# A change to a kernel

A Trainium2 kernel in Tile for eight cores. Each change is traced through the code before it is run; then its result is given, and at the end why.

## The inputs

From the reference program:

~~~python
kernel_name = 'mk_xattn_ffn_d1_seqx_r2_aa3513'
~~~

The reference program's inputs, by name, type and shape, before any split over the cores:

~~~text
x: bfloat16 [8, 512, 512]
ctx_1024: bfloat16 [8, 77, 512]
L0_xattn_Wq: bfloat16 [512, 512]
L0_xattn_bq: bfloat16 [512]
L0_xattn_Wk: bfloat16 [512, 512]
L0_xattn_bk: bfloat16 [512]
L0_xattn_Wv: bfloat16 [512, 512]
L0_xattn_bv: bfloat16 [512]
L0_xattn_Wo: bfloat16 [512, 512]
L0_xattn_bo: bfloat16 [512]
L0_ffn_ln1_weight: bfloat16 [512]
L0_ffn_ln1_bias: bfloat16 [512]
L0_ffn_ln2_weight: bfloat16 [512]
L0_ffn_ln2_bias: bfloat16 [512]
L0_ffn_qkv_weight: bfloat16 [768, 512]
L0_ffn_proj_weight: bfloat16 [512, 512]
L0_ffn_router_weight: bfloat16 [512, 8]
L0_ffn_moe_w1: bfloat16 [8, 512, 1024]
L0_ffn_moe_w2: bfloat16 [8, 1024, 512]
~~~

## The kernel

This version passes the check below. Parts that the changes do not touch are left out, as marked.

~~~python
import math
import concourse.bass as bass
from concourse import mybir
from concourse.masks import make_identity
from concourse.replica_groups import get_dma_mask_from_physical, logical_to_physical_core_id
AF = mybir.ActivationFunctionType
OP = mybir.AluOpType
F32 = mybir.dt.float32
BF = mybir.dt.bfloat16
F16 = mybir.dt.float16
I32 = mybir.dt.int32
U32 = mybir.dt.uint32
ET = mybir.EngineType
AX = mybir.AxisListType
GROUP = [list(range(8))]
EPS = 1e-5
CAP = 1280.0
NEG = -1.0e30
SCALE = 1.0 / (32.0 ** 0.5)
HALF = 256
RLO, RHI = 1.0e-33, 1.0e25
def input_shard_spec():
    return {}
def kernel(tc, ins, outs):
    nc = tc.nc
    out = outs[0]
    V, S, G, PE = nc.vector, nc.scalar, nc.gpsimd, nc.tensor
# ... lines 28 to 201 left out
    with (
        tc.sbuf_pool(name="const", bufs=1) as cp,
        tc.sbuf_pool(name="wts", bufs=1) as wp,
        tc.sbuf_pool(name="keep", bufs=1) as kp,
        tc.psum_pool(name="ps", bufs=1) as pp,
    ):
        nbank = [0]
        def bank(dtype=F32, n=512, i=None):
            if i is None:
                nbank[0] = (nbank[0] + 1) % 8
                i = nbank[0]
            return pp.tile([128, n], dtype, name=f"b{i}")
        ident = cp.tile([128, 128], BF, name="ident")
        make_identity(nc, ident[:])
        ones = cp.tile([128, 128], BF, name="ones")
        V.memset(ones[:], 1.0)
        tri = cp.tile([128, 128], BF, name="tri")
        V.memset(tri[:], 1.0)
        mhalf = cp.tile([128, 4], F32, name="mhalf")
        V.memset(mhalf[:], -0.5)
        mall = cp.tile([77, 8, 3, 4], BF, name="mall")
        V.memset(mall[:], 1.0)
        fall = cp.tile([128, 8, 8], F32, name="fall")
        V.memset(fall[:], 1.0)
        rows = kp.tile([24, 128], BF, name="rows")
        xt = kp.tile([128, 4, 512], BF, name="xt")
        resid = kp.tile([128, 4, 512], F32, name="resid")
        x1 = kp.tile([128, 4, 512], F32, name="x1")
        hid = kp.tile([128, 4, 512], F32, name="hid")
        mvc = kp.tile([128, 4, 2], F32, name="mvc")
        rc = kp.tile([128, 4], F32, name="rc")
        rwl = kp.tile([128, 4, 8], BF, name="rwl")
        rwb = kp.tile([128, 8], F32, name="rwb")
        euler = kp.tile([128, 4, 1], F32, name="euler")
        V.memset(euler[:], math.e)
        z = kp.tile([128, 4, 512], BF, name="z")
        vecs = kp.tile([128, 24], F32, name="vecs")
        rw = kp.tile([128, 4, 8], BF, name="rw")
        lg = kp.tile([128, 4, 8], F32, name="lg")
        m8 = kp.tile([128, 4, 8], F32, name="m8")
        ix8 = kp.tile([128, 4, 8], U32, name="ix8")
        flag = kp.tile([1, 1], I32, name="flag")
        fcnt = kp.tile([128, 1], BF, name="fcnt")
        fall8 = kp.tile([128, 1], BF, name="fall8")
        def warm(n, i):
            b = bank(i=i)
            for _ in range(n):
                PE.matmul(b[:], ident[:], ones[:].unsqueeze(1).to_broadcast([128, 4, 128]), start=True, stop=True)
        with tc.sbuf_pool(name="A", bufs=1) as ap_, tc.manual_schedule(engines={ET.PE, ET.DVE, ET.Activation, ET.Pool, ET.SP}):
            a1_cm = tc.sbuf_pool(name="A1", bufs=1)
            a1 = a1_cm.__enter__()
            ctx = a1.tile([77, 512], BF, name="ctx")
            wk = a1.tile([128, 4, 512], BF, name="wA")
            wv = ap_.tile([128, 4, 512], BF, name="wB")
            wq = a1.tile([128, 4, 512], BF, name="wq")
            bvb = ap_.tile([128, 512], BF, name="bvb")
            bob = ap_.tile([128, 512], BF, name="bob")
            qkvr = a1.tile([128, 6, 512], BF, name="qkvr")
            def wview(n):
                return ins[n].rearrange("(k p) d -> p k d", p=128)
# ... lines 262 to 267 left out
            nc.sync.dma_start(wk[:], wview("L0_xattn_Wk"))
            nc.sync.dma_start(ctx[:], ins["ctx_1024"][bass.ds(pid, 1), :, :].rearrange("a k d -> (a k) d"))
            nc.sync.dma_start(xt[:], x_rows[:, bass.ds(pid * 4, 4), :])
            nc.sync.dma_start(wv[:], wview("L0_xattn_Wv"))
            nc.sync.dma_start(wq[:], wview("L0_xattn_Wq"))
            for g in range(4):
                nc.sync.dma_start(qkvr[32 * g : 32 * g + 32, :, :], qv[g])
            KW = 4 * 77
            kva = a1.tile([128, 8, KW + 528], BF, name="kva")
            cc_cm = tc.collective(replica_groups=GROUP, shared_outs=[kva[:]], sems=1)
            cc = cc_cm.__enter__()
            kvm = a1.tile([128, KW + 528], BF, name="kvm")
# ... lines 280 to 283 left out
            maskX = cp.tile([77, 12], BF, name="maskX")
            pid_p = G.partition_id()
            G.tensor_copy(maskX[:], mall[:, bass.ds(pid_p, 1), :, :].rearrange("p a b c -> p (a b c)"))
            pi = cp.tile([128, 1], I32, name="pi")
            G.iota(pi[:], pattern=[[0, 1]], base=0, channel_multiplier=1)
            cs = a1.tile([128, 8, 16], F32, name="cs")
            G.iota(cs[:], pattern=[[1, 8], [0, 16]], base=16, channel_multiplier=0, allow_small_or_imprecise_dtypes=True)
            cil = a1.tile([128, 8, 16], F32, name="cil")
            G.iota(cil[:], pattern=[[0, 8], [1, 16]], base=0, channel_multiplier=0, allow_small_or_imprecise_dtypes=True)
            brow = ap_.tile([128, 768], BF, name="brow")
# ... lines 294 to 299 left out
            ctxT = a1.tile([128, 4, 77], BF, name="ctxT")
            b = bank(BF, 1024, i=1)
            for k in range(4):
                PE.transpose(b[:, k * 128 : k * 128 + 77], ctx[:, k * 128 : k * 128 + 128], ident[0:77, 0:77])
            S.copy(ctxT[:], b[:, 0:512].rearrange("p (k c) -> p k c", k=4)[:, :, 0:77])
            b = bank(i=2)
            for m in range(4):
                for k in range(4):
                    PE.matmul(b[:, m * 77 : m * 77 + 77], wk[:, k, m * 128 : m * 128 + 128], ctxT[:, k, :], start=(k == 0), stop=(k == 3))
            mva = ap_.tile([128, 4, 2], F32, name="mva")
            ra = ap_.tile([128, 4], F32, name="ra")
            def xstats(t):
                st = ap_.tile([128, 6], F32, name=f"sta{t}")
                V.bn_stats(st[:], xt[:, t, :])
                V.bn_aggr(mva[:, t, :], st[:])
                if t == 3:
                    V.tensor_scalar(ra[:], mva[:, :, 1], EPS, None, op0=OP.add)
                    G.tensor_tensor(ra[:], ra[:], mhalf[:], op=OP.pow)
            def xnorm(t):
                xn = a1.tile([128, 512], BF, name=f"xn{t}")
                V.tensor_scalar(xn[:], xt[:, t, :], mva[:, t, 0:1], ra[:, t : t + 1], op0=OP.subtract, op1=OP.mult)
                return xn
# ... lines 322 to 339 left out
            wo = ap_.tile([128, 4, 512], BF, name="wB")
            prr = a1.tile([128, 4, 512], BF, name="wA")
# ... lines 342 to 345 left out
            def fetch(e):
                a = w1s[e] = wp.tile([128, 4, 1024], BF, name=f"w1{e % 6}")
                nc.sync.dma_start(a[:], ins["L0_ffn_moe_w1"][e].rearrange("(k p) f -> p k f", p=128))
                c = w2s[e] = wp.tile([128, 8, 512], BF, name=f"w2{e % 6}")
                nc.sync.dma_start(c[:], ins["L0_ffn_moe_w2"][e].rearrange("(k p) f -> p k f", p=128))
            for e in range(6):
                fetch(e)
            xnT = a1.tile([128, 4, 128, 4], BF, name="xnT")
            for t in range(4):
                xn = xn0 if t == 0 else xnorm(t)
                b = bank(BF, 1024, i=4 + t)
                for k in range(4):
                    PE.transpose(b[:, k * 128 : k * 128 + 128], xn[:, k * 128 : k * 128 + 128], ident[:])
                S.copy(xnT[:, :, :, t], b[:, 0:512].rearrange("p (k c) -> p k c", k=4))
            QT = a1.tile([128, 4, 512], BF, name="QT")
            WT = ap_.tile([128, 4, 6, 128], BF, name="WT")
            WTu = a1.tile([128, 4, 6, 128], BF, name="WTu")
            l1bc = ap_.tile([128, 4], BF, name="l1bc")
# ... lines 364 to 367 left out
            iota1 = cp.tile([128, HALF], F16, name="iota1")
            G.iota(iota1[:], pattern=[[1, HALF]], base=1, channel_multiplier=0, allow_small_or_imprecise_dtypes=True)
            iota512 = cp.tile([128, 512], F16, name="iota512")
            G.iota(iota512[:], pattern=[[1, 512]], base=0, channel_multiplier=0, allow_small_or_imprecise_dtypes=True)
            iota8 = cp.tile([128, 8], F32, name="iota8")
            G.iota(iota8[:], pattern=[[1, 8]], base=0, channel_multiplier=0, allow_small_or_imprecise_dtypes=True)
            G.affine_select(fall[:], fall[:], pattern=[[1, 8], [-1, 8]], compare_op=OP.is_gt, fill=0.0, base=0, channel_multiplier=0)
            less = cp.tile([128, 8], F32, name="less")
            G.tensor_copy(less[:], fall[:, bass.ds(pid_p, 1), :].rearrange("p a b -> p (a b)"))
            pf = cp.tile([128, 1], F32, name="pf")
            maskL = ap_.tile([128, 128], BF, name="maskL")
            maskR = ap_.tile([128, 128], BF, name="maskR")
            def masks():
                pr = cp.tile([128, 1], I32, name="pr")
                V.tensor_scalar(pr[:], pi[:], 31, None, op0=OP.bitwise_and)
                prf = cp.tile([128, 2], F32, name="prf")
# ... lines 384 to 386 left out
                lt = a1.tile([128, 128], F32, name="lt")
# ... lines 388 to 395 left out
            aoT = ap_.tile([128, 4, 512], BF, name="aoT")
            rall = ap_.tile([128, 8, 16], F32, name="rall")
            PT = ap_.tile([128, 4, 512], BF, name="PT")
            env = {}
            def copy(eng, o, i):
                (S.copy if eng == "S" else V.tensor_copy)(o, i)
            def scaled(eng, o, i, w):
                if eng == "S":
                    S.activation(o, i, AF.Copy, scale=w)
                else:
                    V.tensor_scalar(o, i, w, None, op0=OP.mult)
            def keep_warm(b, n):
                for _ in range(n):
                    PE.matmul(b, ident[:], ones[:].unsqueeze(1).to_broadcast([128, 4, 128]), start=True, stop=True)
            def transposes(o, src, n=4):
                for k in range(n):
                    PE.transpose(o[:, k * 128 : k * 128 + 128], src(k), ident[:])
# ... lines 413 to 426 left out
            def f32banks(key, bs, w):
                env[key] = [bank(i=i) for i in bs]
                keep_warm(env[key][0][:], w)
                return env[key]
            def bfbank(key, bs, w):
                env[key] = bank(BF, 1024, i=bs[0])
                if w:
                    keep_warm(env[key][:].bitcast(F32), w)
                return env[key]
            def ptile(sp):
                if ("p", sp) not in env:
                    env["p", sp] = (a1.tile([128, 6, 512], BF, name="qkvr") if sp % 2 else a1.tile([128, 4, 512], BF, name="wq"))[0:77, 0:4, :]
                return env["p", sp]
            def x_step(op, ix, eng, bs, w):
                m = int(ix) if ix else 0
                if op == "q":
                    (b,) = f32banks(("q", m), bs, w)
                    for k in range(4):
                        PE.matmul(b[:], wq[:, k, m * 128 : m * 128 + 128], xnT[:, k, :, :].rearrange("p c t -> p (c t)"), start=(k == 0), stop=(k == 3))
                elif op == "qe":
                    b = env["q", m][0]
                    if eng == "V":
                        V.tensor_scalar(QT[:, m, :], b[:], bq[:, m : m + 1], None, op0=OP.add)
                    else:
                        S.activation(QT[:, m, :], b[:], AF.Identity, bias=bq[:, m : m + 1])
                elif op == "wt":
                    transposes(bfbank(("wt", m), bs, w), lambda c: qkvr[:, c, m * 128 : m * 128 + 128], 6)
                elif op == "wu":
                    copy(eng, WTu[:, m, :, :].rearrange("p c d -> p (c d)"), env["wt", m][:, 0:768])
                elif op == "ws":
                    scaled(eng, WT[:, m, :, :].rearrange("p c d -> p (c d)"), env["wt", m][:, 0:768], l1w[:, m : m + 1])
# ... lines 458 to 491 left out
                elif op == "xn":
                    env["ao", m] = a1.tile([128, 512], BF, name=f"xn{m}")
# ... lines 494 to 496 left out
                elif op == "xv":
                    copy(eng, aoT[:, :, m * 128 : m * 128 + 128], env["xt", m][:, 0:512].rearrange("p (m c) -> p m c", m=4))
                elif op == "pt":
                    transposes(bfbank(("pt", m), bs, w), lambda o: prr[:, o, m * 128 : m * 128 + 128])
                elif op == "pe":
                    copy(eng, PT[:, m, :], env["pt", m][:, 0:512])
                elif op == "bi" and m < 3:
                    (b,) = f32banks(("bi", m), bs, w)
                    c0, n = [(0, 4), (4, 2)][m - 1]
                    for k in range(4):
                        PE.matmul(b[0:1, 0 : n * 128], l1bc[:, k : k + 1], WTu[:, k, c0 : c0 + n, :].rearrange("p c d -> p (c d)"), start=(k == 0), stop=(k == 3))
                elif op == "be" and m < 3:
                    c0, n = [(0, 4), (4, 2)][m - 1]
                    copy(eng, brow[0:1, c0 * 128 : (c0 + n) * 128], env["bi", m][0][0:1, 0 : n * 128])
                elif op == "rl":
                    env["l2bb"] = ap_.tile([128, 512], BF, name="bvb")
# ... lines 513 to 525 left out
            xTs = kp.tile([128, 4, 512], BF, name="xt")
            h1 = hid
            mvb = ap_.tile([128, 4, 2], F32, name="mvb")
            rb = ap_.tile([128, 4, 2], F32, name="rb")
            nmr = ap_.tile([128, 4], F32, name="nmr")
            VS = a2.tile([128, 4, 4, 33], BF, name="VS")
            V.memset(VS[:, :, :, 32:33], 1.0)
            def p_step(op, ix, eng, bs, w):
                t = int(ix or 0)
                if op == "b2":
                    env["back2"] = [bank(i=i) for i in bs]
                    for b in env["back2"]:
                        keep_warm(b[:], w)
                elif op == "gt":
                    gelu = kp.tile([128, 1], F32, name="gelu")
                    S.activation(gelu[:], mhalf[:, 0:1], AF.Gelu_apprx_tanh)
                elif op == "wo":
                    (b,) = f32banks(("wo", t), bs, w)
                    for k in range(4):
                        PE.matmul(b[:], aoT[:, k, bass.ds(t, 128, step=4)], wo[:, k, :], start=(k == 0), stop=(k == 3))
                elif op == "wp":
                    V.tensor_tensor(x1[:, t, :], env["wo", t][0][:], x1[:, t, :], op=OP.add)
                    st = ap_.tile([128, 6], F32, name=f"stb{t}")
                    V.bn_stats(st[:], x1[:, t, :])
                    V.bn_aggr(mvb[:, t, :], st[:])
                    V.tensor_scalar(rb[:, t, 0:1], mvb[:, t, 1:2], EPS, None, op0=OP.add)
                    V.tensor_scalar(rb[:, t, 1:2], mvb[:, t, 1:2], 1.0 + EPS, EPS * EPS, op0=OP.mult, op1=OP.add)
                elif op == "pw":
                    G.tensor_tensor(rb[:, t, :], rb[:, t, :], mhalf[:, 0:2], op=OP.pow)
                elif op == "ln":
                    env["ln", t] = a2.tile([128, 512], BF, name=f"ln1{t}")
# ... lines 557 to 559 left out
                elif op == "hid":
                    if eng == "S":
                        S.activation(hid[:, t, :], x1[:, t, :], AF.Identity, scale=rb[:, t, 0:1], bias=nmr[:, t : t + 1])
                    else:
                        G.tensor_scalar(hid[:, t, :], x1[:, t, :], mvb[:, t, 0:1], rb[:, t, 0:1], op0=OP.subtract, op1=OP.mult)
                elif op == "lt":
                    transposes(bfbank(("lt", t), bs, w), lambda k: env["ln", t][:, k * 128 : k * 128 + 128])
                elif op == "le":
                    env["lnT", t] = a2.tile([128, 4, 128], BF, name=f"lnT{t}")
                    copy(eng, env["lnT", t][:].rearrange("p k c -> p (k c)"), env["lt", t][:, 0:512])
                elif op == "qa":
                    (b,) = f32banks(("qa", t), bs, w)
# ... lines 572 to 583 left out
                elif op == "ka":
                    copy(eng, qkT[:, t, 0:4, :].rearrange("p c d -> p (c d)"), env["qa", t][0][:])
                elif op == "kb":
                    copy(eng, qkT[:, t, 4, :], env["qb", t][0][:, 0:128])
                    copy(eng, VS[:, t, :, 0:32], env["qb", t][0][:, 128:256].rearrange("p (g d) -> p g d", g=4))
                elif op == "sc":
                    b4 = f32banks(("sc", t), bs, w)
# ... lines 591 to 594 left out
                elif op == "ex":
                    env["pu", t] = a2.tile([128, 4, 512], BF, name=f"pu{t}")
# ... lines 597 to 608 left out
                elif op == "nm":
                    env["so", t] = a2.tile([128, 512], BF, name=f"ap{t}")
                    normalise(env["av", t], 4 + t, env["so", t], 1)
                elif op == "no":
                    env["so", t] = a2.tile([128, 512], BF, name=f"ap{t}")
# ... lines 614 to 616 left out
                elif op == "ae":
                    env["ao2", t] = a2.tile([128, 4, 128], BF, name=f"ao2{t}")
                    copy(eng, env["ao2", t][:].rearrange("p k c -> p (k c)"), env["at", t][:, 0:512])
                elif op == "pj":
                    (b,) = f32banks(("pj", t), bs, w)
                    for m in range(4):
                        PE.matmul(b[:], env["ao2", t][:, m, :], PT[:, m, :], start=(m == 0), stop=(m == 3))
                elif op == "hp":
                    p_step("ha", ix, eng, bs, w)
                    p_step("hs", ix, eng, bs, w)
                elif op == "ha":
                    V.tensor_tensor(h1[:, t, :], env["pj", t][0][:], hid[:, t, :], op=OP.add)
                elif op == "hs":
                    st = kp.tile([128, 6], F32, name=f"stc{t}")
                    V.bn_stats(st[:], h1[:, t, :])
                    V.bn_aggr(mvc[:, t, :], st[:])
                    V.tensor_scalar(rc[:, t : t + 1], mvc[:, t, 1:2], EPS, None, op0=OP.add)
                elif op == "fa":
# ... lines 635 to 646 left out
                elif op == "ze":
                    env["xT", t] = xTs[:, t, :].rearrange("p (k c) -> p k c", k=4)
                    copy(eng, xTs[:, t, :], env["zt", t][:, 0:512])
                elif op == "lm":
                    if ("lm", t // 2) not in env:
# ... lines 652 to 665 left out
            qkT = a2.tile([128, 4, 5, 128], BF, name="qkT")
            fin_ = a2.tile([128, 128], BF, name="fin_")
# ... lines 668 to 671 left out
        def exact():
            with tc.sbuf_pool(name="F", bufs=1) as fp:
                def load_w(n, src):
                    w = fp.tile([128, 4, 512], BF, name=n)
                    nc.sync.dma_start(w[:], wview(src))
                    return w
                def soft(sc, p, h, k, scale, out_):
                    mx = fp.tile([128, 16], F32, name="mx")
                    V.tensor_reduce(mx[0:p, 0:h], sc, axis=AX.X, op=OP.max)
                    V.tensor_tensor(sc, sc, mx[0:p, 0:h].unsqueeze(2).to_broadcast([p, h, k]), op=OP.subtract)
                    S.activation(sc, sc, AF.Exp, scale=scale)
                    V.tensor_reduce(mx[0:p, 0:h], sc, axis=AX.X, op=OP.add)
                    V.reciprocal(mx[0:p, 0:h], mx[0:p, 0:h])
                    V.tensor_tensor(out_, sc, mx[0:p, 0:h].unsqueeze(2).to_broadcast([p, h, k]), op=OP.mult)
                def norm(o, i):
                    st = fp.tile([128, 6], F32, name="fst")
                    mv = fp.tile([128, 2], F32, name="fmv")
                    r = fp.tile([128, 1], F32, name="fr")
                    V.bn_stats(st[:], i)
                    V.bn_aggr(mv[:], st[:])
                    V.tensor_scalar(r[:], mv[:, 1:2], EPS, None, op0=OP.add)
                    G.tensor_tensor(r[:], r[:], mhalf[:, 0:1], op=OP.pow)
                    V.tensor_scalar(o, i, mv[:, 0:1], r[:], op0=OP.subtract, op1=OP.mult)
                def flip(src, n=4, p=128, w=128):
                    b = bank(BF, 1024)
                    for k in range(n):
                        PE.transpose(b[0:w, k * 128 : k * 128 + p], src(k), ident[0:p, 0:p])
                    return b[0:w, 0 : n * 128].rearrange("q (k c) -> q k c", k=n)[:, :, 0:p]
                xt = kp.tile([128, 4, 512], BF, name="xt")
                nc.sync.dma_start(xt[:], x_rows[:, bass.ds(pid * 4, 4), :])
                fwq, fwk = load_w("fwq", "L0_xattn_Wq"), load_w("fwk", "L0_xattn_Wk")
                fwv, fwo = load_w("fwv", "L0_xattn_Wv"), load_w("fwo", "L0_xattn_Wo")
                fpr = load_w("fpr", "L0_ffn_proj_weight")
                fqr = fp.tile([128, 6, 512], BF, name="fqr")
                for g in range(4):
                    nc.sync.dma_start(fqr[32 * g : 32 * g + 32, :, :], qv[g])
                fbv, fbo = fp.tile([128, 512], BF, name="fbv"), fp.tile([128, 512], BF, name="fbo")
                nc.sync.dma_start(fbv[:], ins["L0_xattn_bv"][:].partition_broadcast(128))
                nc.sync.dma_start(fbo[:], ins["L0_xattn_bo"][:].partition_broadcast(128))
                lp = fp.tile([64, 4], F32, name="lp")
                tq = fp.tile([64, 1], I32, name="tq")
# ... lines 713 to 718 left out
                mA = fp.tile([64, 77], F32, name="mA")
                V.tensor_scalar(mA[:], iota512[0:64, 0:77], lp[:, 1:2], NEG, op0=OP.is_gt, op1=OP.mult)
                mi = fp.tile([128, 128], I32, name="mi")
                G.iota(mi[:], pattern=[[1, 128]], base=1024, channel_multiplier=-1)
                V.tensor_scalar(mi[:], mi[:], 15, None, op0=OP.bitwise_and)
                mB = fp.tile([128, 128], F32, name="mB")
# ... lines 725 to 727 left out
                fx = fp.tile([128, 4, 128, 4], BF, name="fx")
                for t in range(4):
                    xn = fp.tile([128, 512], BF, name="fxn")
                    norm(xn[:], xt[:, t, :])
                    S.copy(fx[:, :, :, t], flip(lambda k: xn[:, k * 128 : k * 128 + 128]))
                fq = fp.tile([128, 4, 512], BF, name="fq")
                for m in range(4):
# ... lines 735 to 738 left out
                fao = fp.tile([128, 4, 512], BF, name="fx")
                fsc = fp.tile([128, 16, 128], F32, name="fsc")
                fP = fp.tile([128, 16, 128], BF, name="fP")
                fPT = fp.tile([128, 16, 128], BF, name="fPT")
                for s in range(8):
                    cx = fp.tile([77, 512], BF, name="fcx")
                    nc.sync.dma_start(cx[:], ins["ctx_1024"][s])
                    cT = fp.tile([128, 4, 77], BF, name="fcT")
                    S.copy(cT[:], flip(lambda k: cx[:, k * 128 : k * 128 + 128], p=77))
                    kT, vv = fp.tile([128, 4, 77], BF, name="fkT"), fp.tile([77, 512], BF, name="fvv")
                    b = bank()
# ... lines 750 to 763 left out
                    for h8 in range(2):
                        S.copy(fPT[0:77, 8 * h8 : 8 * h8 + 8, 0:64], flip(lambda k: fP[0:64, 8 * h8 + k, 0:77], n=8, p=64, w=77))
                    b = bank()
                    for h in range(16):
                        PE.matmul(b[0:64, 32 * h : 32 * h + 32], fPT[0:77, h, 0:64], vv[:, 32 * h : 32 * h + 32], start=True, stop=True)
                    ao = fp.tile([64, 512], BF, name="fa")
                    V.tensor_copy(ao[:], b[0:64, :])
                    S.copy(fao[:, :, s * 64 : s * 64 + 64], flip(lambda k: ao[:, k * 128 : k * 128 + 128], p=64))
                fx1 = kp.tile([128, 4, 512], F32, name="x1")
                fh = kp.tile([128, 4, 512], F32, name="hid")
                for t in range(4):
                    b = bank()
                    for k in range(4):
                        PE.matmul(b[:], fao[:, k, bass.ds(t, 128, step=4)], fwo[:, k, :], start=(k == 0), stop=(k == 3))
                    V.tensor_tensor(fx1[:, t, :], b[:], fbo[:], op=OP.add)
                    V.tensor_tensor(fx1[:, t, :], fx1[:, t, :], xt[:, t, :], op=OP.add)
                    norm(fh[:, t, :], fx1[:, t, :])
                fWT, fPR = fp.tile([128, 4, 6, 128], BF, name="fWT"), fp.tile([128, 4, 512], BF, name="fwq")
                for k in range(4):
                    S.copy(fWT[:, k, :, :], flip(lambda c: fqr[:, c, k * 128 : k * 128 + 128], n=6))
                    S.copy(fPR[:, k, :].rearrange("p (o c) -> p o c", o=4), flip(lambda o: fpr[:, o, k * 128 : k * 128 + 128]))
                for t in range(4):
                    ln = fp.tile([128, 512], BF, name="fxn")
                    norm(ln[:], fh[:, t, :])
                    lT = fp.tile([128, 4, 128], BF, name="flT")
# ... lines 789 to 791 left out
                    qk = fp.tile([128, 5, 128], BF, name="fqk")
# ... lines 793 to 797 left out
                    vs = fp.tile([128, 128], BF, name="fvs")
# ... lines 799 to 808 left out
                    for h8 in range(2):
                        S.copy(fPT[:, 8 * h8 : 8 * h8 + 8, :], flip(lambda k: fP[:, 8 * h8 + k, :], n=8))
                    b = bank()
                    for h in range(16):
                        PE.matmul(b[:, 32 * h : 32 * h + 32], fPT[:, h, :], vs[:, 32 * (h // 4) : 32 * (h // 4) + 32], start=True, stop=True)
                    so_ = fp.tile([128, 512], BF, name="fso")
                    V.tensor_copy(so_[:], b[:])
                    sT = fp.tile([128, 4, 128], BF, name="flT")
                    S.copy(sT[:], flip(lambda k: so_[:, k * 128 : k * 128 + 128]))
                    b = bank()
                    for k in range(4):
# ... lines 820 to 823 left out
                    xT = fp.tile([128, 4, 128], BF, name="fxT")
# ... lines 825 to 833 left out
        def route_and_mix(direct):
            order = tc.manual_schedule(engines={ET.PE, ET.DVE, ET.Activation})
            order.__enter__()
            oh = kp.tile([128, 8, 8], F32, name="oh")
            lo = kp.tile([128, 8, 8], F32, name="lo")
            M = kp.tile([128, 4, 8], BF, name="M")
            oh4 = oh[:].rearrange("p (t i) e -> p t i e", i=2)
            Ms = kp.tile([128, 4, 8], BF, name="Ms")
            Ls = kp.tile([128, 2, 8], BF, name="Ls")
            dd = kp.tile([128, 4, 1], F32, name="dd")
            ee = kp.tile([128, 4, 1], F32, name="ee")
            R = kp.tile([128, 4, 8], F32, name="R")
            R4 = R[:].rearrange("p (a u) e -> p a u e", u=2)
            Re = kp.tile([128, 4, 8], F32, name="Re")
            cnt = [kp.tile([1, 8], I32, name=f"cnt{hf}") for hf in range(2)]
            pos = [kp.tile([1, 8], I32, name=f"pos{hf}") for hf in range(2)]
            off = kp.tile([128, 2, 8], F32, name="off")
            if not direct:
                p_step("b2", "", "P", [5, 6], 1)
            back2 = env["back2"]
            def late(*todo):
                if direct:
                    for step in todo:
                        p_step(*step)
            iob = iota8[:].unsqueeze(1).unsqueeze(1).to_broadcast([128, 2, 2, 8])
            def ixb(hf):
                return ix8[:, 2 * hf : 2 * hf + 2, 0:2].unsqueeze(3).to_broadcast([128, 2, 2, 8])
            def top2(hf):
                ts = slice(2 * hf, 2 * hf + 2)
                V.tensor_tensor(oh4[:, ts, :, :], iob, ixb(hf), op=OP.is_equal)
                V.tensor_tensor(M[:, ts, :], oh4[:, ts, 0, :], oh4[:, ts, 1, :], op=OP.add)
            def ranks(hf):
# ... lines 866 to 871 left out
                V.tensor_tensor(R[:, 2 * hf + 1, :], b[:, 0:8], m0, op=OP.add)
                V.tensor_scalar(cnt[hf][:], b[0:1, 8:16], 1.0, float(HALF), op0=OP.max, op1=OP.min)
                if hf == 0:
                    onehot(0, [0])
# ... lines 876 to 881 left out
            def before(hf):
                q = slice(4 * hf, 4 * hf + 4)
                lo4 = lo[:, q, :].rearrange("p (t i) e -> p t i e", i=2)
                V.tensor_tensor(lo4, iob, ixb(hf), op=(OP.is_gt, OP.is_lt)[hf])
                with nc.allow_low_precision("small whole numbers"):
                    V.tensor_reduce(Ls[:, hf, :], lo[:, q, :].rearrange("p w e -> p e w"), axis=AX.X, op=OP.add)
            def before_done(hf):
                b = bank(i=0)
                PE.matmul(b[:, 0:8], ones[:], Ls[:, hf, :], start=True, stop=True)
                env["before", hf] = b
            def offsets(hf):
                b = env["before", hf]
                V.tensor_copy(pos[hf][:], b[0:1, 0:8])
                V.tensor_copy(off[:, hf, :], b[:, 0:8])
            allc = kp.tile([128, 8, 16], BF, name="allc")
            def exchange():
                V.tensor_tensor(Ms[:, 2, :], Ms[:, 0, :], Ms[:, 1, :], op=OP.add)
                V.tensor_copy(Ms[:, 3, :], fcnt[:].to_broadcast([128, 8]))
                V.tensor_tensor(dd[:], m8[:, :, 1:2], m8[:, :, 0:1], op=OP.subtract)
                with tc.collective(replica_groups=GROUP, shared_outs=[allc[:]], sems=1) as cc:
                    (recv,) = cc.sems
                    inc = cc.remote_dma_broadcast_einops(allc[:], Ms[:, 2:4, :].rearrange("p a e -> p (a e)"), remote_sem=recv, repeat="R p e -> S p R e")
                    cc.wait_inc(recv, inc, acquire=[allc[:]])
                G.tensor_tensor(ee[:], euler[:], dd[:], op=OP.pow)
            TW = kp.tile([128, 4, 2, 2], BF, name="TW")
            sl = kp.tile([128, 4, 2], F32, name="sl")
            gw = kp.tile([128, 4, 2], F32, name="gw")
            pre = kp.tile([128, 4, 8], F32, name="pre")
            lsum = kp.tile([128, 8], F32, name="lsum")
            so = kp.tile([128, 4, 2, 8], F32, name="so")
            fsum = kp.tile([128, 1], F32, name="fsum")
            totb = kp.tile([128, 8], BF, name="totb")
            lessc = kp.tile([128, 8, 8], F32, name="lessc")
            def totals():
                with nc.allow_low_precision("small whole numbers"):
                    V.tensor_reduce(totb[:], allc[:, :, 0:8].rearrange("p r e -> p e r"), axis=AX.X, op=OP.add)
                V.tensor_tensor(lessc[:], allc[:, :, 0:8], less[:].unsqueeze(2).to_broadcast([128, 8, 8]), op=OP.mult)
                V.tensor_reduce(lsum[:], lessc[:].rearrange("p r e -> p e r"), axis=AX.X, op=OP.add)
                V.tensor_reduce(fsum[:], allc[:, :, 8], axis=AX.X, op=OP.add)
                V.tensor_scalar(fall8[:], fsum[:], 1023.5, None, op0=OP.is_lt)
            def gates(part):
                if part == 0:
                    V.tensor_tensor(R4, R4, off[:].unsqueeze(2).to_broadcast([128, 2, 2, 8]), op=OP.add)
                    V.tensor_tensor(so[:], oh4, R[:].unsqueeze(2).to_broadcast([128, 4, 2, 8]), op=OP.mult)
                    V.tensor_reduce(sl[:], so[:], axis=AX.X, op=OP.add)
# ... lines 927 to 939 left out
                else:
# ... lines 941 to 943 left out
                    V.tensor_tensor(so[:], oh4, pre[:].unsqueeze(2).to_broadcast([128, 4, 2, 8]), op=OP.mult)
                    ok = kp.tile([128, 4, 2], F32, name="ok")
                    V.tensor_reduce(ok[:], so[:], axis=AX.X, op=OP.add)
                    V.tensor_scalar(ok[:], ok[:], CAP, None, op0=OP.is_lt)
                    V.tensor_tensor(TW[:, :, :, 1], gw[:], ok[:], op=OP.mult)
            with tc.sbuf_pool(name="B", bufs=1) as bp:
                every = bp.tile([128, 8, 4, 512], BF, name="every")
                out_rows = out.rearrange("s (q r) d -> (s q) r d", r=32).rearrange("p (c t) d -> p c t d", t=4)
                skip = "the counts were clamped when they were stored"
                steps = [(0, e) for e in range(8)] + [(1, e) for e in range(7, -1, -1)]
                N = len(steps)
                st = [{} for _ in steps]
                W_ = 3 * HALF
                Y, SB, Wm, STs = [], [], [], []
                for i in range(2):
                    Wm.append(bp.tile([128, 4, HALF], BF, name=f"Wm{i}"))
                Y.append(bp.tile([128, 4, W_], BF, name="Y0"))
                STs.append(bp.tile([128, 8, 2, HALF], BF, name="ST0"))
                def reuse():
                    a, c = (kp.tile([128, 4, 512], F32, name=n)[:].rearrange("p t d -> p (t d)").bitcast(BF) for n in ("x1", "hid"))
                    Y.append(a[:, 0 : 4 * W_].rearrange("p (a c) -> p a c", a=4))
                    STs.append(c.rearrange("p (e u c) -> p e u c", e=8, u=2))
                    return kp.tile([128, 4, 512], BF, name="xt")
                def load(eng, cv, lo, hi):
                    _, v = nc.values_load_multi_w_load_instructions(cv, engines=[eng], min_val=lo, max_val=hi, skip_runtime_bounds_check_because=skip)
                    return v
                def sel(hf, e0, e1):
                    q = range(8 * hf + e0, 8 * hf + e1)
                    cv = cnt[hf][0:1, e0:e1]
                    for eng, et in ((PE, ET.PE), (V, ET.DVE), (S, ET.Activation)):
                        c = load(et, cv, 1, HALF)
                        for k in range(0, len(q), 4):
                            eng.move_shape([eng.shape_register(r) for r in q[k : k + 4]], [[(1, v), (HALF, 2)] if eng is S else [(1, v)] for v in c[k : k + 4]])
                        if eng is S and q.start == 0:
                            eng.move_shape([S.shape_register(16)], [[(1, c[0])]])
                    for n, (h, e) in enumerate(steps):
                        if h == hf and e0 <= e < e1:
                            k = 8 * hf + e
                            st[n].update(rp=PE.shape_register(k), rv=V.shape_register(k), rs=S.shape_register(k), rk=S.shape_register(16), e=e, hf=hf)
                            st[n]["ST"] = STs[hf][:, e, :, :]
                def place(hf):
                    for n, v in zip(range(8 * hf, 8 * hf + 8), load(ET.Activation, pos[hf][0:1, :], 0, 512)[:: 1 - 2 * hf]):
                        st[n]["off"] = v
                    if hf == 1:
                        for n, v in zip((N - 1, N - 2), load(ET.DVE, pos[1][0:1, 0:2], 0, 512)):
                            st[n]["offv"] = v
                def onehot(n, us=(0, 1)):
                    hf, e = steps[n]
                    for u in us:
                        V.tensor_scalar(STs[hf][:, e, u, :], iota1[:], Re[:, 2 * hf + u, e : e + 1], None, op0=OP.is_equal)
                def dispatch(n, kk, eng="V"):
                    d = st[n]
                    if kk == 0:
                        d["X"] = bp.tile([128, 4, HALF], BF, name=f"xe{n % 2}")
                    b = bank(i=(2, 7)[kk])
                    for k2 in range(2):
                        k = 2 * kk + k2
                        for u in range(2):
                            PE.matmul(
                                b[:, k2 * HALF : k2 * HALF + HALF].shape_from_register(d["rp"]), z[:, 2 * d["hf"] + u, k * 128 : k * 128 + 128],
                                d["ST"][:, u, :].shape_from_register(d["rp"]), start=(u == 0), stop=(u == 1),
                            )
                    for k2 in range(2):
                        k = 2 * kk + k2
                        if eng == "S":
                            S.activation(
                                d["X"][:, k, :].shape_from_register(d["rk"]), b[:, k2 * HALF : k2 * HALF + HALF].shape_from_register(d["rk"]),
                                AF.Identity, scale=l2w[:, k : k + 1], bias=l2b[:, k : k + 1],
                            )
                            continue
                        V.tensor_scalar(
                            d["X"][:, k, :].shape_from_register(d["rv"]), b[:, k2 * HALF : k2 * HALF + HALF].shape_from_register(d["rv"]),
                            l2w[:, k : k + 1], l2b[:, k : k + 1], op0=OP.mult, op1=OP.add,
                        )
                def fc1(n, ff):
                    d = st[n]
                    if ff == 0:
                        d["H"] = bp.tile([128, 8, HALF], BF, name=f"hT{n % 2}")
                    b = bank(i=3 + ff % 2)
                    for f2 in range(2):
                        f = 2 * ff + f2
                        for k in range(4):
                            PE.matmul(
                                b[:, f2 * HALF : f2 * HALF + HALF].shape_from_register(d["rp"]), w1s[d["e"]][:, k, f * 128 : f * 128 + 128],
                                d["X"][:, k, :].shape_from_register(d["rp"]), start=(k == 0), stop=(k == 3),
                            )
                    S.activation(
                        d["H"][:, 2 * ff : 2 * ff + 2, :].rearrange("p a b -> p (a b)").shape_from_register(d["rs"]),
                        b[:].shape_from_register(d["rs"]), AF.Gelu_apprx_tanh,
                    )
                def fc2(n, hh):
                    d = st[n]
                    b = back2[hh]
                    def keep(eng, off, a, c):
                        copy(eng, Y[d["hf"]][:, 2 * hh + a : 2 * hh + c, bass.ds(off, HALF)], b[:, a * HALF : c * HALF].rearrange("p (a c) -> p a c", a=c - a))
                    for h2 in range(2):
                        h = 2 * hh + h2
                        for f in range(8):
                            PE.matmul(
                                b[:, h2 * HALF : h2 * HALF + HALF].shape_from_register(d["rp"]), w2s[d["e"]][:, f, h * 128 : h * 128 + 128],
                                d["H"][:, f, :].shape_from_register(d["rp"]), start=(f == 0), stop=(f == 7),
                            )
                    if n >= N - 2 and hh == 1:
                        keep("V", d["offv"], 0, 1)
                        keep("S", d["off"], 1, 2)
                    else:
                        keep("S", d["off"], 0, 2)
                def packed(hf, u):
                    if u == 0:
                        SB.append(bp.tile([128, 2, 2, 512], BF, name="SB"))
                    for i in range(2):
                        V.tensor_scalar(SB[hf][:, u, i, :], iota512[:], sl[:, 2 * hf + u, i : i + 1], None, op0=OP.is_equal)
                def weigh(hf):
                    b = bank(i=0)
                    for blk in range(4):
                        for m in range(4):
                            u, i = divmod(m, 2)
                            PE.matmul(b[:, 2 * blk : 2 * blk + 2], SB[hf][:, u, i, blk * 128 : blk * 128 + 128], TW[:, 2 * hf + u, i, :], start=(m == 0), stop=(m == 3))
                    tk = bp.tile([128, 4, 2], F32, name=f"tk{hf}")
                    V.tensor_copy(tk[:], b[:, 0:8].rearrange("p (a c) -> p a c", c=2))
                    for blk in range(4):
                        G.tensor_scalar(Wm[hf][:, blk, :], iota512[:, 0:HALF], tk[:, blk, 0:1], tk[:, blk, 1:2], op0=OP.is_equal, op1=OP.mult)
                def turn(hf, blk, i, hs=range(4)):
                    if 0 in hs:
                        env["t", hf, blk] = bank(BF, 1024, i=i)
                    for h in hs:
                        PE.transpose(env["t", hf, blk][:, h * 128 : h * 128 + 128], Y[hf][:, h, blk * 128 : blk * 128 + 128], ident[:])
                def back(hf, blk, eng):
                    y = env["y", hf, blk] = env["ys"][:, blk, :]
                    copy(eng, y, env["t", hf, blk][:, 0:512])
                acc = {}
                def combine(hf, todo, last=False):
                    for u, blk in todo:
                        if blk == 0:
                            acc[u] = bank(i=u)
                        y = env["y", hf, blk]
                        PE.matmul(acc[u][:], Wm[hf][:, blk, u * 128 : u * 128 + 128], y, start=(blk == 0), stop=(blk == 3))
                    if last:
                        ts = (2 * hf, 2 * hf + 1)
                        with tc.collective(replica_groups=GROUP, shared_outs=[every[:, :, t, :] for t in ts], sems=4 if direct else 2, alternate_barrier_sems=direct) as cc:
                            fins = []
                            for u, t in enumerate(ts):
                                fin = bp.tile([128, 512], BF, name=f"fin{u}")
                                V.tensor_tensor(fin[:], acc[u][:], resid[:, t, :], op=OP.add)
                                fins.append(fin)
                            if direct:
                                to_first(cc, ts, fins)
                            else:
                                for u, t in enumerate(ts):
                                    inc = cc.remote_dma_broadcast_einops(every[:, :, t, :], fins[u][:], remote_sem=cc.sems[u], repeat="R p f -> S p R f")
                                    cc.wait_inc(cc.sems[u], inc, acquire=[every[:, :, t, :]])
                        if direct:
                            with tc.If(pid == 0):
                                for t in ts:
                                    for g in (slice(0, 4), slice(4, 8)):
                                        nc.sync.dma_start(out_rows[:, g, t, :], every[:, g, t, :])
                        else:
                            for t in ts:
                                nc.sync.dma_start(out_rows[:, :, t, :], every[:, :, t, :])
                def to_first(cc, ts, fins):
                    for arm in tc.SwitchCoreId([ET.Pool], n=128):
                        r = arm.logical % 8
                        chip = [logical_to_physical_core_id(arm.logical - r + k) for k in range(8)]
                        masks = [get_dma_mask_from_physical(p, chip[0]) for p in chip]
                        for u, t in enumerate(ts):
                            cc.remote_dma(
                                every[:, r, t, :], fins[u][:], remote_sem=cc.sems[2 * u + r // 4], pid=chip[0] % 8, routing_id=arm.pa.rid, dma_engine_mask=masks[r],
                            )
                        if r == 0:
                            for u, t in enumerate(ts):
                                for g in range(2):
                                    cc.wait_inc(cc.sems[2 * u + g], sum(bin(m).count("1") for m in masks[4 * g : 4 * g + 4]), acquire=[every[:, 4 * g : 4 * g + 4, t, :]])
                if True:
                    top2(0)
                    ranks(0)
                    sel(0, 0, 2)
                    dispatch(0, 0)
                    dispatch(0, 1, "S")
                    before(0)
                    dispatch(1, 0)
                    for n in range(N + 1):
                        nxt, one, two = n + 1 < N, n < N, 1 <= n
                        if nxt and n:
                            dispatch(n + 1, 0)
                        if one:
                            fc1(n, 0)
                            fc1(n, 1)
                        if nxt:
                            dispatch(n + 1, 1)
                        if n == 0:
                            sel(0, 2, 8)
                            before_done(0)
                        if n == 6:
                            env["ys"] = reuse()
                            sel(1, 0, 8)
                        if two:
                            fc2(n - 1, 0)
                        if n + 2 < N:
                            onehot(n + 2)
                        if n == 0:
                            offsets(0)
                            late(("hs", "3", "V", [], 0), ("pz", "3", "G", [], 0))
                        if n == 1:
                            late(("hp", "2", "V", [], 0), ("pz", "2", "G", [], 0), ("rs", "3", "G", [], 0), ("rs", "2", "G", [], 0))
                        if n == 2:
                            late(("z", "3", "V", [], 0), ("z", "2", "V", [], 0))
                        if n == 3:
                            late(("zt", "3", "P", [0], 0), ("ze", "3", "S", [], 0), ("zt", "2", "P", [1], 0), ("ze", "2", "S", [], 0))
                        if n == 4:
                            late(("lm", "2", "P", [0], 0), ("lm", "3", "P", [0], 0), ("lg", "1", "V", [], 0))
                            top2(1)
                        if n == 5:
                            ranks(1)
                            exchange()
                            before(1)
                        if n == 6:
                            before_done(1)
                            offsets(1)
                            gates(0)
                        if n == 7:
                            totals()
                        if n == 8:
                            gates(3)
                        if n in (9, 10):
                            turn(0, 2 * n - 18, 2)
                            back(0, 2 * n - 18, "V")
                        if one:
                            fc1(n, 2)
                            fc1(n, 3)
                        if two:
                            fc2(n - 1, 1)
                        if n in (9, 10):
                            turn(0, 2 * n - 17, 7)
                            back(0, 2 * n - 17, "V")
                        if n in (11, 12):
                            combine(0, [(u, blk) for blk in (2 * n - 22, 2 * n - 21) for u in range(2)], n == 12)
                        if n == 0:
                            place(0)
                        if n in (6, 7):
                            gates(n - 5)
                            packed(0, n - 6)
                        if n == 7:
                            place(1)
                        if n in (10, 11):
                            packed(1, n - 10)
                        if n in (9, 13):
                            weigh(n // 13)
                        e = {1: 6, 2: 7, 9: 1, 10: 0}.get(n)
                        if e is not None:
                            fetch(e)
                    for hs in ((0, 1), (2, 3)):
                        for blk in range(4):
                            turn(1, blk, (7, 2, 3, 4)[blk], hs)
                            if 3 in hs:
                                back(1, blk, "VSVV"[blk])
                    combine(1, [(u, blk) for u in range(2) for blk in range(4)], True)
            order.__exit__(None, None, None)
        route_and_mix(True)
        lost = nc.values_load(flag[0:1, 0:1], min_val=0, max_val=128)
        with tc.If(lost > 0):
            exact()
            for e in range(6):
                fetch(e)
            route_and_mix(False)
~~~

## The check

Each version is built for the chip and then run in the instruction-level simulator with its race detector on. The run must end, and the outputs must be finite and agree with the reference within bounds. A version can fail by a data race, a semaphore race, a deadlock, NaN or inf, wrong values, a read of memory that it has not written, or a refusal by the build. The simulator fills memory that was never written with NaN and refuses most reads of bytes that still belong to an earlier tile. Tile gives a tile its slot at its first write; tiles of one tag take their slots in the order in which the code first writes them, while other ready work may be reordered; a deadlock over slots is found when the kernel is built.

## Change 1, to the kernel above

~~~diff
--- before.py
+++ after.py
@@ -984,9 +984,6 @@
                 def place(hf):
                     for n, v in zip(range(8 * hf, 8 * hf + 8), load(ET.Activation, pos[hf][0:1, :], 0, 512)[:: 1 - 2 * hf]):
                         st[n]["off"] = v
-                    if hf == 1:
-                        for n, v in zip((N - 1, N - 2), load(ET.DVE, pos[1][0:1, 0:2], 0, 512)):
-                            st[n]["offv"] = v
                 def onehot(n, us=(0, 1)):
                     hf, e = steps[n]
                     for u in us:
@@ -1033,9 +1030,7 @@
                     )
                 def fc2(n, hh):
                     d = st[n]
-                    b = back2[hh]
-                    def keep(eng, off, a, c):
-                        copy(eng, Y[d["hf"]][:, 2 * hh + a : 2 * hh + c, bass.ds(off, HALF)], b[:, a * HALF : c * HALF].rearrange("p (a c) -> p a c", a=c - a))
+                    b = bank(i=7) if n == N - 1 and hh else back2[hh]
                     for h2 in range(2):
                         h = 2 * hh + h2
                         for f in range(8):
@@ -1043,11 +1038,7 @@
                                 b[:, h2 * HALF : h2 * HALF + HALF].shape_from_register(d["rp"]), w2s[d["e"]][:, f, h * 128 : h * 128 + 128],
                                 d["H"][:, f, :].shape_from_register(d["rp"]), start=(f == 0), stop=(f == 7),
                             )
-                    if n >= N - 2 and hh == 1:
-                        keep("V", d["offv"], 0, 1)
-                        keep("S", d["off"], 1, 2)
-                    else:
-                        keep("S", d["off"], 0, 2)
+                    S.copy(Y[d["hf"]][:, 2 * hh : 2 * hh + 2, bass.ds(d["off"], HALF)], b[:].rearrange("p (a c) -> p a c", a=2))
                 def packed(hf, u):
                     if u == 0:
                         SB.append(bp.tile([128, 2, 2, 512], BF, name="SB"))
@@ -1193,7 +1184,7 @@
                             fetch(e)
                     for hs in ((0, 1), (2, 3)):
                         for blk in range(4):
-                            turn(1, blk, (7, 2, 3, 4)[blk], hs)
+                            turn(1, blk, (6, 2, 3, 4)[blk], hs)
                             if 3 in hs:
                                 back(1, blk, "VSVV"[blk])
                     combine(1, [(u, blk) for u in range(2) for blk in range(4)], True)
~~~

### Trace

1. The diff by hunk.
 - `place`: drops the DVE load of `pos[1][0:1, 0:2]` and the `offv` entries for steps 15 and 14.
 - `fc2` head: `b` becomes `bank(i=7)` when `n == N - 1 and hh`, else `back2[hh]`; the helper `keep` is removed.
 - `fc2` tail: the split DVE/ACT evacuation becomes one `S.copy` of `b[:]`, 512 columns, into `Y` at `d["off"]` for every step.
 - Last `turn` loop: block 0 moves from PSUM tag `b7` to `b6`.

2. `place`. Does anything still read `offv`? Its only printed reader was `keep("V", d["offv"], 0, 1)`, which is gone too. `off` is still set by `st[n]["off"] = v` for 8 steps per half: `place(0)` at n = 0 covers steps 0 to 7, and `place(1)` at n = 7 covers 8 to 15. It is loaded on `ET.Activation`, the engine that now does the whole copy, so the register is on the right engine. The first use in half 1 is `fc2(8, 0)` at n = 9. This hunk closes.

3. Widths of the copy. `b[:].rearrange("p (a c) -> p a c", a=2)` is [128, 2, 256] fp32 from PSUM; the target is `Y[hf][:, 2*hh : 2*hh+2, bass.ds(off, 256)]`, bf16 in SBUF. ScalarE may read PSUM. With `off` at most 512 and `W_` = 768, the end is at most 768, in range. For every step before 14 this equals the old `keep("S", d["off"], 0, 2)`.

4. What the matmuls write. With N = 16 the loop runs n = 0 to 16, and `fc2(n - 1, ...)` covers steps 0 to 15.
 - Each matmul targets `b[:, h2 * HALF : h2 * HALF + HALF].shape_from_register(d["rp"])`.
 - `sel` sets the PE register with `[(1, v)]`, where v comes from `cnt`, loaded in the range 1 to 256.
 - The columns written per half are therefore 0 to v-1, not all 256.
 - One half is two t-tiles, 256 rows, with two picks each: 512 picks over 8 experts, 64 on average. All eight counts cannot be near 256, and step 15 (hf 1, e = 0) reaches 256 only if every row picks expert 0.

5. What the copy reads. It names all 512 columns and carries no `shape_from_register`. How were columns v to 255 covered for `back2`? The `b2` step runs `env["back2"] = [bank(i=i) for i in bs]` and then `keep_warm(b[:], w)`. That is a matmul of `ident` against a [128, 4, 128] broadcast of `ones`, 512 columns on 128 partitions, so the whole bank is written. For the second route `w` is 1 as printed; the first route's `b2` call is in left-out lines. The same two tiles then live through all the steps, so their tails hold finite data of their own tile.

6. The new tile. For step 15, hh = 1, `bank(i=7)` calls `pp.tile([128, 512], F32, name="b7")`: a fresh tile, taking the slot at its first matmul. No `keep_warm` and no memset comes before it. The matmuls f = 0 to 7 for h2 = 0 write columns 0 to v-1, and for h2 = 1 columns 256 to 256+v-1. Then `S.copy` reads 0 to 511. With v near 64, about 192 columns of each half have not been written under this tile.

7. Do those columns belong to someone earlier? Tag `b7` was last used by `dispatch(15, 1)` at n = 14, before that by other `dispatch(n, 1)` calls, and by `turn(0, ..., 7)` at n = 9 and 10. Those bytes belong to earlier tiles, and the check refuses such a read. `start=(f == 0)` does not rescue it: the PSUM page of the Trainium skill says the first matmul clears the written bits over the bank but leaves unwritten data alone, so the tail keeps old data.

8. Would the tail matter by value? `before(1)` compares with `is_lt`, so an offset counts picks of higher experts. Expert 0 comes last, and its live columns end at 512. The stale tail lands in `Y` columns from 512 upward, while `turn` reads only `blk * 128` up to 512. The values would thus be harmless; the read itself is the fault.

9. How do the other users of short tiles differ? `dispatch` reads through `b[...].shape_from_register(d["rv"])` or `d["rk"]`, and `fc1` reads `b[:].shape_from_register(d["rs"])`, where ACT's register is `[(1, v), (HALF, 2)]`, v columns in each of two halves. Both read exactly what was written. The new `S.copy` alone has full width over a fresh short tile.

10. `b7` slot order. Could its first write wait for ever? It waits for the evacuation of `dispatch(15, 1)` on DVE, issued at n = 14, which needs nothing later. No cycle.

11. `turn(1, 0, 6, ...)`. Is `back2[1]` still live? Its last use is now `fc2(14, 1)` at n = 15; step 15 with hh = 1 uses `b7`. The first transpose into the new `b6` waits for that step's `S.copy`, which stands earlier on ACT. The banks 6, 2, 3, 4 stay distinct, and `combine` uses 0 and 1. In the second route `p_step("b2", ...)` makes a new `b6` after `back(1, 0, "V")` has read the old one. No conflict or cycle appears.

12. `Y` writes. The ACT copies overlap in columns, but ACT is strict FIFO and Tile tracks the overlaps; dropping the DVE writer removes a cross-engine case. The transposes of `Y[1]` depend on these copies. Nothing fails here.

13. Weighing. Every operand is legal, and the order and slots hold. One fault remains: in the first route, at n = 16, the full-width `S.copy` reads columns of the fresh `b7` tile that its register-shaped matmuls did not write. It is met on any schedule unless expert 0's count is 256. The forecast is a refused read of memory still holding another tile's data.

Verdict before the run: it reads memory that it has not written, or goes out of bounds (chance of passing: 7 in 100).

### Result

The version read memory that it had not written, or went out of bounds.

~~~text
concourse.bass_interp.WorkerFailure: Worker process crashed during simulation: 1 (exit code 1), 2 (exit code 1), 3 (exit code 1), 4 (exit code 1), 5 (exit code 1), 6 (exit code 1), 7 (exit code 1), 8 (exit code 1)
Worker 1 raised RuntimeError: Attempt to read data for psum tensor b7_3596 (id: 219) accessed memory that's potentially conflicting with
- b7_1198 (line 213, id: 92)
- b7_2031 (line 213, id: 147)
- b7_2756 (line 213, 
~~~

## Why change 1 failed

Another version passed the same check. Against the failing version:

~~~diff
--- before.py
+++ after.py
@@ -1030,7 +1030,7 @@
                     )
                 def fc2(n, hh):
                     d = st[n]
-                    b = bank(i=7) if n == N - 1 and hh else back2[hh]
+                    b = env["last"] if n == N - 1 and hh else back2[hh]
                     for h2 in range(2):
                         h = 2 * hh + h2
                         for f in range(8):
@@ -1124,6 +1124,9 @@
                         if n == 0:
                             sel(0, 2, 8)
                             before_done(0)
+                        if n == N - 1:
+                            env["last"] = bank(i=7)
+                            V.memset(env["last"][:], 0.0)
                         if n == 6:
                             env["ys"] = reuse()
                             sel(1, 0, 8)
~~~

The rule comes from the message and the stated check: most reads of bytes still held by an earlier tile are refused.

For step 15, `b = bank(i=7) if n == N - 1 and hh else back2[hh]` opens a fresh `b7` tile. Its matmuls write through `.shape_from_register(d["rp"])`, set to `[(1, v)]`: v columns at 0 and v at 256. The new `S.copy` reads `b[:]`, all 512. With v below 256, 2 × (256 − v) columns hold old data, about 384 at the average of 64. `b7_3596` is this tile, since the repair below alters no other `b7` tile and passes; `b7_1198`, `b7_2031` and `b7_2756` are earlier users of the tag.

Full-width reads stood in the passing kernel too, but of `back2`, whose tiles the `b2` step fills with `keep_warm(b[:], w)`; the first route's call is left out.

The repair opens the tile at `n == N - 1`, clears it with `V.memset(env["last"][:], 0.0)`, and has `fc2` use `env["last"]`. That cures the read: every column is defined.

Only the checker objects, by the code (not run on a chip): expert 0 is placed last, its live columns in `Y` end at 512 and the tail goes above, while `turn` reads 0 to 511. Allocation had already put the tile after its predecessors.

The trace in hindsight. The forecast was right. Steps 4, 6 and 7 decided it: v columns written per half, no fill before, 512 read. Recounted: 17 trips, steps 0 to 15, 512 picks per half, 64 on average, about 192 unwritten columns in each half, `dispatch(15, 1)` at n = 14. Step 8 is confirmed by `is_lt` for half 1: offset 512 − c0, live end 512.

Step 5 rests partly on the left-out first-route `b2` call, as it says; step 11 also takes `back2[1]` as `b6` there, which is printed only for the second route. The result settles that earlier `b7` tiles own the bytes. No second fault was named, and the passing version shows none.

To carry over. When a change moves an accumulator from a long-lived, fully written PSUM tile to a fresh one, compare the columns its register-shaped matmuls write with the columns the evacuation reads.
